# A change to a kernel

A Trainium2 kernel in raw Bass. Each change is traced through the code before it is run; then its result is given, and at the end why.

## The inputs

The reference program's inputs, by name, type and shape:

~~~text
x: float32 [2, 1024, 256]
ctx_1024: float32 [2, 154, 256]
mask_BxS2_bf1: bool [2, 154]
mask_Bx1xSxS2_if1: int32 [2, 1, 1024, 154]
L0_attn_W_DKV: float32 [256, 64]
L0_attn_W_UK: float32 [64, 256]
L0_attn_W_UV: float32 [64, 256]
L0_attn_W_UQ: float32 [256, 256]
L0_attn_W_O: float32 [256, 256]
L0_xattn_gm: float32 [256]
L0_xattn_bm: float32 [256]
L0_xattn_gl: float32 [256]
L0_xattn_bl: float32 [256]
L0_xattn_Wq: float32 [256, 1024]
L0_xattn_Wk: float32 [256, 1024]
L0_xattn_Wv: float32 [256, 1024]
L0_xattn_Wo: float32 [1024, 256]
L0_ffn_router_w: float32 [256, 8]
L0_ffn_router_b: float32 [8]
L0_ffn_expert_w: float32 [8, 256, 256]
L0_ffn_expert_b: float32 [8, 256]
L1_attn_Wqkv: float32 [768, 256]
L1_attn_bqkv: float32 [768]
L1_attn_Wproj: float32 [256, 256]
L1_attn_bproj: float32 [256]
L1_xattn_Wq: float32 [256, 256]
L1_xattn_bq: float32 [256]
L1_xattn_Wk: float32 [256, 256]
L1_xattn_bk: float32 [256]
L1_xattn_Wv: float32 [256, 256]
L1_xattn_bv: float32 [256]
L1_xattn_Wo: float32 [256, 256]
L1_xattn_bo: float32 [256]
L1_ffn_w_gate: int32 [768, 256]
L1_ffn_w_up: int32 [768, 256]
L1_ffn_w_down: int32 [256, 768]
L2_attn_in_proj_w: float32 [256, 1024]
L2_attn_conv_w: float32 [512, 4]
L2_attn_conv_b: float32 [512]
L2_attn_x_proj_w: float32 [512, 48]
L2_attn_dt_proj_w: float32 [16, 512]
L2_attn_dt_proj_b: float32 [512]
L2_attn_A_log: float32 [512, 16]
L2_attn_D: float32 [512]
L2_attn_out_proj_w: float32 [512, 256]
L2_attn_ln_g: float32 [256]
L2_attn_ln_b: float32 [256]
L2_attn_ff_w1: float32 [256, 1024]
L2_attn_ff_b1: float32 [1024]
L2_attn_ff_w2: float32 [1024, 256]
L2_attn_ff_b2: float32 [256]
L2_xattn_w_sim: float32 [768]
L2_xattn_b_sim: float32 [1]
L2_xattn_W_qv: float32 [1024, 256]
L2_xattn_b_qv: float32 [256]
L2_ffn_ln1_w: float32 [256]
L2_ffn_ln2_w: float32 [256]
L2_ffn_wq: float32 [256, 256]
L2_ffn_wk: float32 [256, 256]
L2_ffn_wv: float32 [256, 256]
L2_ffn_wo: float32 [256, 256]
L2_ffn_gate_w: float32 [8, 256]
L2_ffn_w1: float32 [8, 512, 256]
L2_ffn_w2: float32 [8, 256, 512]
L2_ffn_w3: float32 [8, 512, 256]
L3_attn_W_DQ: float32 [128, 16]
L3_attn_W_UQ: float32 [16, 128]
L3_attn_W_DKV: float32 [256, 16]
L3_attn_W_UKV: float32 [32, 256]
L3_attn_W_QR: float32 [64, 16]
L3_attn_W_KR: float32 [64, 16]
L3_attn_W_O: float32 [16, 16]
L3_attn_q_norm_w: float32 [16]
L3_attn_k_norm_w: float32 [16]
L3_xattn_Wq: float32 [256, 256]
L3_xattn_Wk: float32 [256, 256]
L3_xattn_Wv: float32 [256, 256]
L3_xattn_Wo: float32 [256, 256]
L3_xattn_bo: float32 [256]
L3_ffn_wq: float32 [256, 256]
L3_ffn_bq: float32 [256]
L3_ffn_wk: float32 [256, 256]
L3_ffn_bk: float32 [256]
L3_ffn_wv: float32 [256, 256]
L3_ffn_bv: float32 [256]
L3_ffn_wo: float32 [256, 256]
L3_ffn_bo: float32 [256]
L3_ffn_ln1_g: float32 [256]
L3_ffn_ln1_b: float32 [256]
L3_ffn_ln2_g: float32 [256]
L3_ffn_ln2_b: float32 [256]
L3_ffn_wr: float32 [256, 8]
L3_ffn_w1: float32 [8, 256, 1024]
L3_ffn_b1: float32 [8, 1024]
L3_ffn_w2: float32 [8, 1024, 256]
L3_ffn_b2: float32 [8, 256]
~~~

## The kernel

This version passes the check below. Parts that the changes do not touch are left out, as marked.

~~~python
from contextlib import ExitStack
import numpy as np
import concourse.bass as bass
from concourse import mybir
F32 = mybir.dt.float32
BF16 = mybir.dt.bfloat16
I32 = mybir.dt.int32
U8 = mybir.dt.uint8
ALU = mybir.AluOpType
ACT = mybir.ActivationFunctionType
AX = mybir.AxisListType
NEG = -1e30
BIG = 1e30
S = 1024
NT = 16
KC = 154
D = 256
# ... lines 18 to 24 left out
        self.seen = {}
    def after(self, toks):
        for sem, value in toks:
            if self.seen.get(sem.name, 0) < value:
                self.seen[sem.name] = value
                self.items.append(waiter(sem, value))
# ... lines 31 to 47 left out
def build(nc, ins, out, phases):
    ctx = ExitStack()
    with ctx:
# ... lines 51 to 53 left out
        ac = Lane(sem("s_act"))
        dv = Lane(sem("s_dve"))
        gp = Lane(sem("s_pool"))
        sp = Lane(sem("s_sp"))
# ... lines 58 to 60 left out
        PS = ctx.enter_context(nc.psum_tensor("PS", [128, 8, 512], F32))
        def view(off, dims, dt=F32, p0=0, p1=128):
            n = int(np.prod(dims))
            words = n if dt in (F32, I32) else n // 2
            ap = AR[p0:p1, off:off + words]
            if dt != F32:
                ap = ap.bitcast(dt)
            if len(dims) == 1:
                return ap
            names = "abcd"[:len(dims)]
            return ap.rearrange(f"p ({' '.join(names)}) -> p {' '.join(names)}",
                                **{k: v for k, v in zip(names, dims)})
# ... lines 73 to 75 left out
            def take(self, dims, dt=F32, p0=0, p1=128):
                n = int(np.prod(dims))
                words = n if dt in (F32, I32) else (n + 1) // 2
                off = self.at
                self.at += words
                assert self.at <= self.hi, (self.at, self.hi)
                return view(off, dims, dt, p0, p1)
# ... lines 83 to 87 left out
        scr = Heap(20500, TOT)
        X = fixed.take([NT, D])
        XNT = fixed.take([2, 2048])
        consts = fixed.take([840])
        ident = consts[:, 0:128]
        anti = consts[:, 128:256]
# ... lines 94 to 107 left out
        def mm(o, l, r, start, stop, w=(), inc=False, tile=None):
            if tile is None:
                return pe.put(lambda e: e.matmul(o, l, r, start=start, stop=stop), w, inc)
            return pe.put(lambda e: e.matmul(o, l, r, start=start, stop=stop, tile_position=tile), w, inc)
# ... lines 112 to 122 left out
        def tt(q, o, a, b, op, w=()):
            return q.put(lambda e: e.tensor_tensor(o, a, b, op), w)
        def ts(q, o, a, s1, s2, op0, op1, w=()):
            if op1 is None:
                return q.put(lambda e: e.tensor_scalar(o, a, s1, None, op0), w)
            return q.put(lambda e: e.tensor_scalar(o, a, s1, s2, op0, op1), w)
# ... lines 129 to 134 left out
        def cp(q, o, i, w=()):
            if q is ac:
                return act(o, i, ACT.Copy, w)
            return q.put(lambda e: e.tensor_copy(o, i), w)
        def fill(q, o, v, w=()):
            return q.put(lambda e: e.memset(o, v), w)
        def recip(o, i, w=()):
            return dv.put(lambda e: e.reciprocal(o, i), w)
        def dma(o, i, s, w=()):
            sp.after(w)
            sp.items.append(lambda e: e.dma_start(o, i).then_inc(s, 16))
# ... lines 146 to 151 left out
        pf = {b: [] for b in range(8)}
        turn = [0]
# ... lines 154 to 156 left out
        class Load:
# ... lines 158 to 160 left out
            def add(self, o, i, w=()):
                dma(o, i, self.sem, w)
                self.n += 16
            @property
            def ready(self):
# ... lines 166 to 183 left out
        def load_w(heap, name, parts=128, width=None, dt=F32):
# ... lines 185 to 187 left out
            half = (n + 1) // 2
# ... lines 189 to 194 left out
        def stats(src, n, heap, eps, rows=128, w=()):
# ... lines 196 to 211 left out
        def normalise(dst, src, mv, rs, i, rows=128, w=()):
            return ts(dv, dst, src, mv[0:rows, i, 0:1], rs[0:rows, i:i + 1], ALU.subtract, ALU.mult, w)
        def normalised(dst, src, heap, eps, w=()):
# ... lines 215 to 220 left out
            def root(g):
# ... lines 222 to 225 left out
                s_ = slice(4 * g, 4 * g + 4)
                t = ts(dv, sd[:, s_], mv[:, s_, 1], eps, None, ALU.add, None, [t2])
                roots[g] = act(sd[:, s_], sd[:, s_], ACT.Sqrt, [t])
            def scale(g):
                s_ = slice(4 * g, 4 * g + 4)
# ... lines 231 to 240 left out
        def to_T(src, dst, chunks, ready, idn=None, mul=None, add=None, banks=range(8), groups=4, order=None):
# ... lines 242 to 276 left out
        def rms_T(src, wcol, eps, keep=None):
            mark = scr.at
            sq = scr.take([2, D])
# ... lines 280 to 297 left out
        def add_proj(dst, lhs, nchunks, rhs, bias=None, tiles=range(NT), w=(), banks=range(8)):
            pe.after(w)
            n = 0
            toks = []
            for g in range(0, len(tiles), 2):
                b = banks[n % len(banks)]
                n += 1
                for k in range(2):
                    i = tiles[g + k]
                    o = PS[:, b, 256 * k:256 * k + 256]
                    for c in range(nchunks):
                        last = (c == nchunks - 1) and bias is None
                        t = mm(o, lhs(c, i), rhs(c), c == 0, last, pf[b], inc=(last and k == 1))
                    if bias is not None:
                        t = mm(o, ones[0:1, 0:128], bias, False, True, (), inc=(k == 1))
                i = tiles[g]
                v = dst[:, i:i + 2, :]
                t = tt(dv, v, PS[:, b, :].rearrange("p (k c) -> p k c", k=2), v, ALU.add, [t])
                pf[b] = [t]
                toks.append(t)
            return toks
        class Attention:
            def __init__(self, KV, causal, qkv, post=None, bound=None, bias=None):
                self.KV, self.causal, self.qkv, self.post, self.bound, self.bias = KV, causal, qkv, post, bound, bias
                self.qS = [scr.take([8, S], BF16) for _ in range(2)]
                kn = S if KV == S else 160
                self.kS = [scr.take([8, kn], BF16) for _ in range(2)]
                self.nk = (KV + 127) // 128
                self.vE = [scr.take([self.nk, 152]) for _ in range(2)]
                self.vh = [v[:, :, 0:136].rearrange("p t (h e) -> p t h e", e=17) for v in self.vE]
                self.P = [scr.take([2, 512]) for _ in range(2)]
# ... lines 329 to 336 left out
                self.ri = scr.take([4, 4, 1])
                for v in self.vE:
                    fill(gp, v, 0.0)
                for v in self.ST:
# ... lines 341 to 348 stand in the diff
                self.st_free = [[], [], []]
                self.r_free = [[], [], []]
                self.banks = [0, 1, 2, 3, 4, 5, 7]
                self.n_bank = 0
# ... lines 353 to 356 left out
            def prep(self, s):
                b, hh, par = s // 2, s % 2, s % 2
                self.seg_ready[par] = []
                if self.KV == S:
# ... lines 361 to 365 left out
                for t, rows, hq, hk in work:
                    st = {}
                    splits.append(lambda t=t, rows=rows, hq=hq, hk=hk, st=st: self.split(b, hh, par, t, rows, hq, hk, st))
                    turns.append([lambda t=t, rows=rows, st=st, z=z: self.turn(par, t, rows, z, st)
# ... lines 370 to 377 left out
            def split(self, b, hh, par, t, rows, hq, hk, st):
# ... lines 379 to 382 left out
                ps = PS[0:rows, bank, :]
                tok = self.qkv(b, hh, t, rows, hq, hk, ps, pf[bank])
                lo, hi = (0 if hq else 1), (2 if hk else 1)
# ... lines 386 to 438 left out
            def turn(self, par, t, rows, z, st):
                bank = self.bank()
                x = st["x"]
                pb = PS[:, bank, :].bitcast(BF16).rearrange("p (h n) -> p h n", h=8)
                for h in range(8):
                    tok = tr(pb[0:112, h, 0:rows], self.ST[x][0:rows, z, h, :], identb[0:rows, 0:rows],
                             st["done"] + pf[bank], inc=(h == 7))
                self.st_free[x] = self.st_free[x] + [tok]
                dst = (self.qS if z == 0 else self.kS)[par]
                e = cp(evac_lane(), dst[0:QM, :, 128 * t:128 * t + rows], pb[0:QM, :, 0:rows],
                       [tok] + self.seg_free[par])
                pf[bank] = [e]
                self.seg_ready[par].append(e)
            def max_pieces(self, s, g, qb, u):
# ... lines 453 to 456 left out
                KV = self.KV
# ... lines 458 to 498 left out
                def fin1():
# ... lines 500 to 502 left out
                    else:
                        t = ts(dv, self.nm, self.m2[:, :, :, 0], -1.0, None, ALU.mult, None, [t])
                    t = cp(dv, self.Mst[:, :, :, 0], self.nm, [t] + st_m["free"])
                    t = tt(dv, self.Mst[:, :, :, 1], self.nm, self.Mst[:, :, :, 0], ALU.subtract, [t])
                    st["m"] = t
                def fin2():
# ... lines 509 to 513 left out
                    st_m["free"] = [tok]
                    es = []
                    for j in range(4):
                        es.append(cp(dv, qS[QH:QM, 4 * g + j, 512 * qb:512 * qb + 512], pb[32 * j:32 * j + 2, 0:512],
                                     [tok] + self.seg_ready[par]))
                    pf[bank] = es
                    self.m_ready[u] = es
# ... lines 521 to 524 left out
            def exp_unit(self, s, g, qb, u, side):
                par, b, hh = s % 2, s // 2, s % 2
                qS, kS, vE = self.qS[par], self.kS[par], self.vE[par]
                nk = 4 * (qb + 1) if self.causal else self.nk
                q0 = 512 * qb
                steps = [(t, jj) for t in range(nk) for jj in range(2)]
                pend = None
                mw = self.m_ready[u]
                def pv(item):
# ... lines 534 to 541 stand in the diff
                last = None
                for n, (t, jj) in enumerate(steps):
                    rows = min(128, self.KV - 128 * t)
                    lo = 0
                    diag = self.causal and t >= 4 * qb
                    if diag:
                        lo = 128 * (t - 4 * qb)
                    pr = n % 2
                    for k in range(2):
                        h = 4 * g + 2 * jj + k
                        bank = 2 * pr + k
                        tok = mm(PS[0:rows, bank, lo:512], kS[0:QM, h, 128 * t:128 * t + rows], qS[0:QM, h, q0 + lo:q0 + 512],
                                 True, not diag, pf[bank] + mw, inc=(k == 1 and not diag))
                        if diag:
                            tok = mm(PS[0:rows, bank, lo:lo + 128], identb, maskT, False, True, (), inc=(k == 1))
                    v = PS[0:rows, 2 * pr:2 * pr + 2, lo:512]
                    if self.bound is not None:
                        bt = self.bound[1][0:rows, t, b * S + q0:b * S + q0 + 512]
                        tok = tt(dv, v, v, bc(bt.unsqueeze(1), [rows, 2, 512]), ALU.min, [tok])
                    e = act(self.P[pr][0:rows, :, lo:512], v, ACT.Exp, [tok] + self.p_free[pr], scale=0.25)
# ... lines 562 to 564 left out
                    if pend is not None:
                        pv(pend)
                    pend = (t, jj, rows, lo, pr, e)
                    side()
                last = pv(pend)
                w = cp(ac, self.Oc, PS[:, 6, :], [last] + self.oc_free)
# ... lines 571 to 585 left out
            def run(self):
# ... lines 587 to 598 left out
                for u, (s, g, qb) in enumerate(units):
# ... lines 600 to 603 left out
                    if u + 1 < len(units):
                        k = -(-len(pre) // max(1, 3 - u % 4))
                        own, pre = pre[:k], pre[k:]
                        mx = self.max_pieces(*units[u + 1], u + 1)
# ... lines 608 to 622 left out
                    nk = 4 * (qb + 1) if self.causal else self.nk
                    calls = 4 * nk - 1
                    at = [0, 0]
# ... lines 626 to 638 left out
        def project_T(O, wo, bias, dst):
            ready = {}
            def turn(k):
                ready[k] = []
                for c in range(2):
                    bk = (2 * k + c) % 4
                    for j in range(4):
                        t = tr(PS[:, bk, 128 * j:128 * j + 128], O[:, 4 * k + j, 128 * c:128 * c + 128], ident, pf[bk], inc=(j == 3))
                    t = cp(ac, XNT[:, c, 512 * k:512 * k + 512], PS[:, bk, :], [t])
                    pf[bk] = [t]
                    ready[k].append(t)
            turn(0)
            for k in range(4):
                if k + 1 < 4:
                    turn(k + 1)
                add_proj(dst, lambda c, i: XNT[:, c, 128 * i:128 * i + 128], 2, wo, bias, tiles=range(4 * k, 4 * k + 4),
                         w=ready[k], banks=(4 + 2 * (k % 2), 5 + 2 * (k % 2)))
        def add_bias(dst, bias):
            for k in range(4):
                v = dst[:, 4 * k:4 * k + 4, :]
                tt(gp, v, v, bc(bias.unsqueeze(1), [128, 4, D]), ALU.add)
        def plain_qkv(wq, wtok):
            def f(b, hh, t, rows, hq, hk, ps, w):
                pe.after([wtok])
                r0 = b * S + 128 * t
                tok = None
                if hq and hk:
                    src, lo, hi = (lambda c: XNT[:, c, r0:r0 + 128]), 0, 384
                elif hq:
                    src, lo, hi = (lambda c: XNT[:, c, r0:r0 + 128]), 0, 128
                else:
                    k0 = KC * b + 128 * t
                    src, lo, hi = (lambda c: ctxT[:, c, k0:k0 + rows]), 128, 384
                for c in range(2):
                    tok = mm(ps[:, lo:hi], src(c), wq(c, hh, lo, hi), c == 0, c == 1, w, inc=(c == 1))
                return tok
            return f
        def w_seg(wap):
            v = wap.rearrange("p (c s n) -> p c s n", c=2, s=2)
            return lambda c, hh, lo, hi: v[:, c, hh, lo:hi]
# ... lines 679 to 681 left out
        W = {}
        def load_0():
            WB[0].clear()
            W[0] = load_w(WB[0], "pk0")
# ... lines 686 to 700 stand in the diff
            for k in range(4):
                for c in range(2):
                    t = mm(PS[0:64, k, :], dkv[:, c, :], XNT[:, c, 512 * k:512 * k + 512], c == 0, c == 1, pf[k], inc=(c == 1))
                t = cp(evac_lane(), ckv[0:64, 512 * k:512 * k + 512], PS[0:64, k, :], [t])
# ... lines 705 to 707 left out
            out_proj(att, wo, None, X, wt)
# ... lines 709 to 714 left out
        def phase_1():
            (wa, ta), (wb, tb), _ = W[1]
            wq = wa[:, 0:2048].rearrange("p (c n) -> p c n", c=2)
# ... lines 718 to 723 left out
            KV = S + KC
            KR = 97
            qT = [scr.take([S]) for _ in range(4)]
            kT = [scr.take([KV]) for _ in range(4)]
            qB = [scr.take([S], BF16) for _ in range(4)]
            kB = [scr.take([KV], BF16) for _ in range(4)]
            for y in range(4):
                for v, w_ in ((qT, 0.0), (qB, 0.0), (kT, 1.0), (kB, 1.0)):
                    fill(gp, v[y][64:128], w_, [gp.now])
# ... lines 733 to 740 left out
            ct = scr.take([4, D])
            m8 = mk8.bitcast(U8)[0:1, 0:308]
            lm.add(m8, ins["mask8"])
            for b in range(2):
                lm.add(ct[:, 2 * b, :], ins["ctx"][b, 0:128, :])
                lm.add(ct[0:26, 2 * b + 1, :], ins["ctx"][b, 128:154, :])
            dv.after([lm.ready])
            ts(dv, mk[0:1, 0:308], m8, -1.0, -NEG, ALU.add, ALU.mult)
            for b in range(2):
                for z in range(2):
                    rows = 128 if z == 0 else 26
                    i = 2 * b + z
                    mv, rs = stats(lambda _, i=i, rows=rows: ct[0:rows, i, :], 1, scr, 1e-5, rows=rows)
                    t = normalise(ct[0:rows, i, :], ct[0:rows, i, :], mv, rs, 0, rows)
                    for c in range(2):
                        p = tr(PS[:, i, 128 * c:128 * c + rows], ct[0:rows, i, 128 * c:128 * c + 128], ident[0:rows, 0:rows],
                               [t] + pf[i], inc=(c == 1))
                    for c in range(2):
                        t = ts(dv, fT[:, c, KC * b + 128 * z:KC * b + 128 * z + rows], PS[:, i, 128 * c:128 * c + rows],
                               g[:, 2, c:c + 1], g[:, 3, c:c + 1], ALU.mult, ALU.add, [p])
                    pf[i] = [t]
            vE = scr.take([10, 8, 65])
            P = [scr.take([2, 512]) for _ in range(2)]
            O = scr.take([8, 512])
            OT = scr.take([2, 4, 128])
            Mst = scr.take([8, 65])
            m2 = scr.take([8, 3])
# ... lines 768 to 774 stand in the diff
                if t < 8:
                    return XNT[:, c, b * S + 128 * t:b * S + 128 * t + 128]
                lo = KC * b + 128 * (t - 8)
                return fT[:, c, lo:lo + (128 if t == 8 else 26)]
            kvrows = [128] * 9 + [26]
            st = {"p": [[], []], "oc": [], "free": [[], [], [], []], "mst": [], "o_free": [], "slot": 0}
            def proj(b, j, hds):
# ... lines 782 to 786 left out
                for z, k in ((0, 0), (1, 0), (1, 1), (1, 2), (0, 1)):
                    def piece(z=z, k=k):
                        n = 512 if k < 2 else KC
                        for c in range(2):
                            src = XNT[:, c, b * S + 512 * k:b * S + 512 * k + 512] if k < 2 else fT[:, c, KC * b:KC * b + KC]
                            tok = mm(PS[:, 7, 0:n], (wk if z else wq)[:, c, 128 * j:128 * j + 128], src, c == 0, c == 1, pf[7], inc=(c == 1))
                        F, H_ = (kT, kB) if z else (qT, qB)
                        for i in range(2):
                            y = ys[i]
                            s_ = slice(512 * k, 512 * k + n)
                            v = PS[64 * i:64 * i + 64, 7, 0:n]
                            ta = cp(dv, F[y][0:64, s_], v, [tok] + st["free"][y])
                            tb = cp(ac, H_[y][0:64, s_], F[y][0:64, s_], [ta] + st["free"][y])
                            w_ = [ta, tb]
                            if z == 1 and k == 2 and j < 2:
                                w_.append(cp(dv, F[y][96:97, s_], mk[0:1, KC * b:KC * b + KC], st["free"][y]))
                                w_.append(cp(dv, H_[y][96:97, s_], mk[0:1, KC * b:KC * b + KC], st["free"][y]))
# ... lines 804 to 807 left out
            def maxes(y, hd):
                pcs = []
                for qt in range(8):
                    for k in range(3):
                        def mx(qt=qt, k=k):
# ... lines 813 to 824 left out
                es = []
                for k in range(2):
                    def fin2(k=k):
                        for j in range(4):
                            tok = tr(PS[0:65, 7, 128 * j:128 * j + 128], Mst[:, 4 * k + j, :], ident, [hd["m"]] + pf[7], inc=(j == 3))
                        e = cp(dv, qT[y][64:65, 512 * k:512 * k + 512], PS[64:65, 7, :], [tok] + st["free"][y])
                        pf[7] = [e]
                        st["mst"] = [tok]
                        es.append(e)
                        hd["rdy"] = es + [x for v in hd["q"] + hd["k"] for x in v]
                    pcs.append(fin2)
                return pcs
            def v_half(b, hh, w):
                for t in range(10):
                    bank = 4 + t % 3
                    rows = kvrows[t]
                    for c in range(2):
                        tok = mm(PS[0:rows, bank, :], kvsrc(b, t, c), wv[:, c, 512 * hh:512 * hh + 512], c == 0, c == 1,
                                 pf[bank], inc=(c == 1))
                    e = cp(evac_lane(), vE[0:rows, t, :, 0:64], PS[0:rows, bank, :].rearrange("p (h d) -> p h d", h=8), [tok] + w)
# ... lines 845 to 847 left out
            def exp_head(h, y, hd, side):
                hl = h % 8
                steps = [(qb, pr) for qb in range(2) for pr in range(5)]
                pend = []
                late = []
                def pv():
# ... lines 854 to 861 stand in the diff
                        w = cp(ac, Oc[0:65, :], PS[0:65, 6, :], [tok] + st["oc"])
                        pf[6] = [w]
                        def finish():
# ... lines 865 to 870 left out
                            e = tt(dv, O[:, 4 * qb:4 * qb + 4, 64 * hl:64 * hl + 64], v4[:, :, 0:64], bc(ri, [128, 4, 64]),
# ... lines 872 to 874 left out
                for n, (qb, pr) in enumerate(steps):
                    px = n % 2
                    for k in range(2):
                        t = 2 * pr + k
                        rows = kvrows[t]
                        tok = mm(PS[0:rows, 2 * px + k, :], kT[y][0:KR, 128 * t:128 * t + rows],
                                 qT[y][0:KR, 512 * qb:512 * qb + 512], True, True, pf[2 * px + k] + hd["rdy"], inc=True)
                    if pr < 4:
                        e = [act(P[px], PS[:, 2 * px:2 * px + 2, :], ACT.Exp, [tok] + st["p"][px], scale=0.125)]
                    else:
                        e = [act(P[px][:, 0, :], PS[:, 2 * px, :], ACT.Exp, [tok] + st["p"][px], scale=0.125),
                             act(P[px][0:26, 1, :], PS[0:26, 2 * px + 1, :], ACT.Exp, [], scale=0.125)]
                    pf[2 * px] = e
                    pf[2 * px + 1] = e
                    side(2 * n, 2 * len(steps))
                    if pend:
                        pv()
                    pend.append((qb, pr, px, e))
# ... lines 893 to 903 left out
            for n, (b, h) in enumerate(order):
                hh = h // 8
# ... lines 906 to 911 left out
                if n + 1 < len(order):
                    mx = maxes((n + 1) % 4, hds[n + 1])
# ... lines 914 to 921 left out
                at = [0]
# ... lines 923 to 952 left out
        def softmax8(l, heap, w=()):
            mx = heap.take([NT])
# ... lines 955 to 963 left out
        def first_max(l, heap, w=()):
            mx = heap.take([NT])
# ... lines 966 to 987 left out
        def phase_2():
            w, wt = W[2]
# ... lines 990 to 1035 left out
        def phase_3():
            w, wt = W[3]
# ... lines 1038 to 1048 left out
            mx = [scr.take([2, 16]) for _ in range(2)]
# ... lines 1050 to 1054 left out
            for i in range(8):
                x = i % 2
                ts_ = []
                for b in range(2):
                    for z in range(2):
                        bank = 4 * x + 2 * b + z
                        lo, hi = (0, 512) if z == 0 else (512, 768)
# ... lines 1062 to 1089 left out
        def phase_4():
            w, wt = W[4]
            wq = w_seg(w[:, 0:1536])
# ... lines 1093 to 1106 left out
        def phase_5():
            wi, wt = W[5]
# ... lines 1109 to 1172 left out
        def phase_6():
# ... lines 1174 to 1176 left out
            at = [0]
            def part(n):
                v = wa[:, at[0]:at[0] + n]
                at[0] += n
                return v
            inp = part(2048).rearrange("p (c n) -> p c n", c=2)
            xpw = part(256).rearrange("p (c n) -> p c n", c=4)
            opw = part(1024).rearrange("p (c n) -> p c n", c=4)
            fw1 = part(2048).rearrange("p (c n) -> p c n", c=2)
            dtw = part(512)
            cw = part(16).rearrange("p (c n) -> p c n", c=4)
            cb = part(4)
            dtb = part(4)
            alog = part(64).rearrange("p (c n) -> p c n", c=4)
            Dc = part(4)
            lg = part(2)
            lb = part(2)
            fb1 = part(8)
            fb2 = part(256)
# ... lines 1196 to 1199 left out
            u = scr.take([4, S])
            de = scr.take([4, S])
            du = scr.take([4, S])
            dbl_at = scr.at
            dbl = scr.take([S])
            MO = scr.take([NT, D])
            da_at = scr.at
            dA = [scr.take([4, 512]) for _ in range(2)]
            dB = [scr.take([4, 512]) for _ in range(2)]
# ... lines 1209 to 1215 stand in the diff
            rbc = dB[1][:, 0, :]
# ... lines 1217 to 1222 stand in the diff
            def flipped_T(w):
                order = [7, 6, 5, 4, 3, 2, 1, 0, 15, 14, 13, 12, 11, 10, 9, 8]
                xn = view(da_at, [NT, D])
                done = normalised(xn, X, Heap(dbl_at, dbl_at + S), 1e-5)
                for k in range(4):
                    for c in range(2):
                        bank = 4 + (2 * k + c) % 4
                        for j in range(4):
                            i = order[4 * k + j]
                            t = mm(PS[:, bank, 128 * j:128 * j + 128], xn[:, i, 128 * c:128 * c + 128], anti, True, True, pf[bank] + [done[i]], inc=(j == 3))
                        t = cp(ac, XNT[:, c, 512 * k:512 * k + 512], PS[:, bank, :], [t] + w)
                        pf[bank] = [t]
                pe.after([t])
            def xz(b, chunk, half, bank):
                for c in range(2):
                    t = mm(PS[:, bank, :], inp[:, c, 128 * chunk:128 * chunk + 128],
                           XNT[:, c, b * S + 512 * half:b * S + 512 * half + 512], c == 0, c == 1, pf[bank], inc=(c == 1))
                return t
            def pre_a(sq, free):
                b = sq % 2
                z0 = [fill(dv, v[:, 0:3], 0.0, free) for v in xp]
                xpf = [free, free]
                silu = []
                for c in range(4):
                    x = c % 2
                    for half in range(2):
                        bank = 2 * x + half
                        t = xz(b, c, half, bank)
                        t = act(xp[x][:, 3 + 512 * half:515 + 512 * half], PS[:, bank, :], ACT.Copy, [t] + xpf[x])
                        pf[bank] = [t]
                    t = ts(dv, u[:, c, :], xp[x][:, 0:S], cw[:, c, 0:1], cb[:, c:c + 1], ALU.mult, ALU.add, [t] + z0)
                    for i in range(1, 4):
                        t = stt(u[:, c, :], xp[x][:, i:i + S], cw[:, c, i:i + 1], u[:, c, :], ALU.mult, ALU.add, [t])
# ... lines 1256 to 1266 stand in the diff
                    e = cp(ac, dbl[0:16, s_], PS[0:16, 4 + half, :], [p] + free)
                    ee.append(e)
                for half in range(2):
                    s_ = slice(512 * half, 512 * half + 512)
                    src = PS[32:64, 4 + half, :]
                    t1 = cp(dv, bcs[0:32, s_], src, [p, dv.now] + free)
                    t1 = tt(dv, rbc[0:32, 0:512], src, bcs[0:32, s_], ALU.subtract, [t1])
                    pf[4 + half] = [ee[half], t1]
                    t2 = cp(dv, bcs[32:64, s_], rbc[0:32, 0:512], [t1])
                    t2 = cp(dv, mid[0:32, 0:512], rbc[0:32, 0:512], [t1])
                    t2 = tt(dv, bcs[64:96, s_], rbc[0:32, 0:512], mid[0:32, 0:512], ALU.subtract, [t2])
                n = 0
                lasts = []
                for half in range(2):
                    s_ = slice(512 * half, 512 * half + 512)
# ... lines 1282 to 1301 stand in the diff
                n = 0
                es = []
                for half in range(2):
                    for c in range(4):
                        bank = n % 4
                        p = xz(b, 4 + c, half, bank)
                        a = act(dB[0][:, bank, :], PS[:, bank, :], ACT.Silu, [p, t] + szf[bank])
                        pf[bank] = [a]
                        s_ = slice(512 * half, 512 * half + 512)
                        e = tt(dv, du[:, c, s_], du[:, c, s_], dB[0][:, bank, :], ALU.mult, [a, t])
                        szf[bank] = [e]
# ... lines 1313 to 1341 stand in the diff
                def spread(k):
                    half, n = seq[k]
                    x = k % 2
                    s_ = slice(512 * half, 512 * half + 512)
                    pb = mm(PS[:, 4 + x, :], bc(eye3[0:96, n:n + 1], [96, 128]), bcs[0:96, s_], True, True, pf[4 + x], inc=True)
                    pc = mm(PS[:, 6 + x, :], bc(eye3[0:96, 16 + n:17 + n], [96, 128]), bcs[0:96, s_], True, True, pf[6 + x], inc=True)
                    for c in range(4):
                        a = act(dA[x][:, c, :], de[:, c, s_], ACT.Exp, dAf[x], scale=An[:, c, n:n + 1])
# ... lines 1350 to 1352 left out
                def bu(k):
                    half, n = seq[k]
                    x = k % 2
                    s_ = slice(512 * half, 512 * half + 512)
                    t = tt(dv, dB[x], du[:, :, s_], bc(PS[:, 4 + x, :].unsqueeze(1), [128, 4, 512]), ALU.mult, [made[k][0]] + dBf[x])
# ... lines 1358 to 1360 left out
                def ysum(k):
                    half, n = seq[k]
# ... lines 1363 to 1368 left out
                def out_half(half, y):
                    s_ = slice(512 * half, 512 * half + 512)
                    for c in range(4):
                        t = stt(du[:, c, s_], u[:, c, s_], Dc[:, c:c + 1], PS[:, c, :], ALU.mult, ALU.add, y + [dv.now])
# ... lines 1373 to 1376 left out
                for k, (half, n) in enumerate(seq):
                    x = k % 2
                    if k == 16:
                        y = ysum(15)
# ... lines 1381 to 1390 stand in the diff
                        t2 = dv.put(lambda e, c=c, x=x, ini=ini: e.tensor_tensor_scan(
                            out=h[x][:, c, :], data0=dA[x][:, c, :], data1=dB[x][:, c, :], initial=ini, op0=ALU.mult, op1=ALU.add),
                            [made[k][1]] + Bf[x] + hf[x][c // 2:c // 2 + 1])
                        if c % 2 == 1:
                            hw = []
                            c2 = slice(c - 1, c + 1)
                            if half == 0:
                                hw = [cp(gp, hl[:, n, c2], h[x][:, c2, 511], [t2])]
# ... lines 1399 to 1413 left out
                t = dv.now
                es = post_z(sq, t)
                if sq < 3:
# ... lines 1417 to 1426 stand in the diff
            st_at = scr.at
            layer_norm_T(src=MO, keep=xn, mul=lambda c: lg[:, c:c + 1], add=lambda c: lb[:, c:c + 1])
            scr.at = st_at
            add_bias(X, fb2)
# ... lines 1431 to 1434 left out
            pend = None
            def down(item):
                x, k, hr = item
                add_proj(X, lambda c, i: hT[x][:, c, 128 * (i - 4 * k):128 * (i - 4 * k) + 128], 8, lambda c: fw2[:, c, :],
                         None, tiles=range(4 * k, 4 * k + 4), w=hr, banks=(4, 5, 6, 7))
                hTf[x] = [pe.now]
            for k in range(4):
# ... lines 1442 to 1451 left out
                if pend is not None:
                    down(pend)
                pend = (x, k, hr)
            down(pend)
        def load_7():
            WB[1].clear()
            W[7] = load_w(WB[1], "pk7")
        def phase_7():
# ... lines 1460 to 1469 stand in the diff
            XN = scr.take([NT, D])
            layer_norm_T(keep=XN)
            HQ = scr.take([NT, D])
# ... lines 1473 to 1480 left out
            PT = [scr.take([2, 128]) for _ in range(2)]
            ml = scr.take([2])
            M = scr.take([2])
            e_ = scr.take([NT])
# ... lines 1485 to 1492 stand in the diff
                p = mm(PS[0:1, 0, 0:308], ws[:, 1, c:c + 1], ctxT[:, c, :], c == 0, c == 1, pf[0], inc=(c == 1))
            t = ts(dv, rr[0:1, :], PS[0:1, 0, 0:308], row[0:1, 256:257], None, ALU.add, None, [p, t])
            pf[0] = [t]
# ... lines 1496 to 1498 left out
            for i in range(NT):
# ... lines 1500 to 1509 left out
                p = tr(PS[0:26, bk + 1, 128:256], Pm[x][:, 128:154], ident, (), inc=True)
                pfree[x] = [p]
                e1 = cp(ac, PT[x][:, 0, :], PS[:, bk + 1, 0:128], [p] + ptfree[x])
# ... lines 1513 to 1519 stand in the diff
            t = red(ml, nm.rearrange("p (b t) -> p b t", b=2), ALU.min, [dv.now], neg=True)
            t = gp.put(lambda e: e.partition_all_reduce(M, ml, 128, bass.bass_isa.ReduceOp.max), [t])
            t = ts(dv, M, M, -1.0, None, ALU.mult, None, [t])
# ... lines 1523 to 1535 left out
            for b in range(2):
                for c in range(2):
                    t2 = stt(w4[:, b, c, :], wq[:, 6 + c, :], hc[:, b, c:c + 1], wq[:, c, :], ALU.mult, ALU.add, [t])
            barrier()
            to_T(lambda i, c: HQ[:, i, 128 * c:128 * c + 128], lambda c, k: hqT[:, c, 512 * k:512 * k + 512], 2, lambda i: [])
            barrier()
            tt(gp, prod[:, 0, :], XNT[:, 0, :], hqT[:, 0, :], ALU.mult)
            tt(dv, prod[:, 1, :], XNT[:, 1, :], hqT[:, 1, :], ALU.mult)
            barrier()
# ... lines 1545 to 1551 stand in the diff
            l2 = heap.take([NT, 8])
            t = stt(l2, oh1, NEG, l, ALU.mult, ALU.add, [t])
            oh2, t = first_max(l2, heap, [t])
            return oh1, oh2, l2, t
# ... lines 1556 to 1558 left out
        def add_H(H):
            for k in range(4):
                v = X[:, 4 * k:4 * k + 4, :]
                tt([dv, gp][k % 2], v, v, H[:, 4 * k:4 * k + 4, :], ALU.add, [q.now for q in (dv, gp)])
        def phase_8():
            w, wt = W[8]
# ... lines 1565 to 1567 left out
            sp.after([fill(gp, zt, 0.0)])
            zero_rows(xg8, 6144, zt)
            zero_done = zeros.ready
# ... lines 1571 to 1574 left out
            for q in lanes:
                q.after([wt])
            att = Attention(S, False, plain_qkv(w_seg(w[:, 0:1536]), wt))
# ... lines 1578 to 1595 left out
            tmp = scr.take([NT, 8])
# ... lines 1597 to 1677 left out
            pend = None
            nb = 0
            for j in range(NTL):
# ... lines 1681 to 1708 left out
                pend = (j, w2, hr)
# ... lines 1710 to 1714 left out
        def phase_9():
            w, wt = W[9]
# ... lines 1717 to 1728 left out
            def qkv(b, hh, t, rows, hq, hk, ps, w):
                r0 = b * S + 128 * t
# ... lines 1731 to 1739 left out
            sq = [att.P[0][:, x, :].rearrange("p (s n) -> p s n", s=2) for x in range(2)]
# ... lines 1741 to 1784 left out
        def phase_10():
            w, wt = W[10]
            b1 = scr.take([NT, KC])
            bT = scr.take([2, 2048])
            row = scr.take([256])
            ld = Load("d_p10")
# ... lines 1791 to 1821 left out
        def phase_11():
            w, wt = W[11]
# ... lines 1824 to 1828 left out
            row = scr.take([1024])
            ld = Load("d_p11")
# ... lines 1831 to 1871 left out
            tmp = scr.take([NT, 8])
# ... lines 1873 to 1944 left out
            pend = None
            for e in range(8):
# ... lines 1947 to 1976 left out
                pend = (e, w2, b2, hr)
# ... lines 1978 to 2055 left out
        lo = Load("d_out")
# ... lines 2057 to 2090 left out
def every(v):
    v = np.asarray(v).reshape(1, -1)
    return np.broadcast_to(v, (128, v.shape[1]))
# ... lines 2094 to 2098 left out
    return np.stack([np.asarray(a).reshape(2, 128) for a in (bq, bk, bv)], 1).reshape(1, 768)
def cat(*a):
    return np.ascontiguousarray(np.concatenate(a, axis=1))
# ... lines 2102 to 2116 left out
def layout(I):
# ... lines 2118 to 2122 left out
    o["ctxT"] = ch(ctx.reshape(308, 256).T)
    o["mask8"] = np.ascontiguousarray(I["mask_BxS2_bf1"]).view(np.uint8).reshape(1, 308)
    o["mask32"] = np.asarray(I["mask_Bx1xSxS2_if1"])
    a = {k[8:]: np.asarray(v) for k, v in I.items() if k.startswith("L0_attn_")}
    ukv = np.stack([a["W_UK"].reshape(64, 2, 128), a["W_UV"].reshape(64, 2, 128)], 2).reshape(64, 512)
    o["pk0"] = cat(ch(a["W_DKV"]), pad_rows(ukv), ch(a["W_UQ"]), ch(a["W_O"]))
# ... lines 2129 to 2132 left out
    o["pk2"] = cat(ch(a["expert_w"].transpose(1, 0, 2).reshape(256, 2048)), ch(a["router_w"]), every(a["router_b"]))
# ... lines 2134 to 2136 left out
    o["pk3r"] = every(np.concatenate([a["bqkv"], a["bproj"]]))
    a = {k[9:]: np.asarray(v) for k, v in I.items() if k.startswith("L1_xattn_")}
    o["pk4"] = cat(seg(a["Wq"].T, a["Wk"].T, a["Wv"].T), ch(a["Wo"].T))
    o["pk4r"] = every(cat(seg_row(a["bq"], a["bk"], a["bv"]), a["bo"].reshape(1, 256)))
    a = {k[7:]: np.asarray(v) for k, v in I.items() if k.startswith("L1_ffn_")}
    o["pk5"] = cat(ch(a["w_gate"].T), ch(a["w_up"].T), ch(a["w_down"].T))
    a = {k[8:]: np.asarray(v) for k, v in I.items() if k.startswith("L2_attn_")}
    o["pk6"] = cat(ch(a["in_proj_w"]), ch(np.concatenate([a["x_proj_w"][:, 0:16], np.zeros((512, 16), np.float32), a["x_proj_w"][:, 16:48]], 1)), ch(a["out_proj_w"]), ch(a["ff_w1"]), pad_rows(a["dt_proj_w"]), ch(a["conv_w"]),
                   cols(a["conv_b"]), cols(a["dt_proj_b"]), ch(a["A_log"]), cols(a["D"]), cols(a["ln_g"]), cols(a["ln_b"]), cols(a["ff_b1"]),
                   every(a["ff_b2"]))
# ... lines 2147 to 2153 stand in the diff
    a = {k[8:]: np.asarray(v) for k, v in I.items() if k.startswith("L3_attn_")}
    o["pk9"] = cat(a["W_DQ"], np.ascontiguousarray(a["W_UQ"].T), ch(a["W_DKV"]), ch(a["W_UKV"].T), pad_rows(a["W_KR"]), pad_rows(a["W_QR"]),
                   pad_rows(a["W_O"].T), every(a["q_norm_w"]), every(a["k_norm_w"]))
    a = {k[9:]: np.asarray(v) for k, v in I.items() if k.startswith("L3_xattn_")}
    o["pk10"] = cat(seg(a["Wq"].T, a["Wk"].T, a["Wv"].T), ch(a["Wo"].T))
    o["pk10r"] = every(a["bo"])
    a = {k[7:]: np.asarray(v) for k, v in I.items() if k.startswith("L3_ffn_")}
    o["pk11"] = cat(seg(a["wq"], a["wk"], a["wv"]), ch(a["wo"]), cols(a["ln1_g"]), cols(a["ln1_b"]), cols(a["ln2_g"]), cols(a["ln2_b"]),
                    ch(a["wr"]))
    o["pk11r"] = every(cat(seg_row(a["bq"], a["bk"], a["bv"]), a["bo"].reshape(1, 256)))
    o["pk11e"] = np.stack([cat(ch(a["w1"][e]), cols(a["b1"][e]), ch(a["w2"][e]), every(a["b2"][e])) for e in range(8)])
# ... lines 2165 to 2178 left out
~~~

## The check

Each version is built for the chip and then run in the instruction-level simulator with its race detector on. The run must end, and the outputs must be finite and agree with the reference within bounds. A version can fail by a data race, a semaphore race, a deadlock, NaN or inf, wrong values, a read of memory that it has not written, or a refusal by the build. The simulator fills memory that was never written with NaN and refuses most reads of bytes that still belong to an earlier tile.

## Change 1, to the kernel above

~~~diff
--- before.py
+++ after.py
@@ -341,8 +341,11 @@
                     fill(gp, v, 0.0)
                 fill(gp, self.Mst, 0.0)
                 g = gp.now
+                full, part = KV // 128, KV % 128
                 for v in self.vh:
-                    fill(gp, v[:, :, :, 16:17], 1.0, [g])
+                    fill(gp, v[:, 0:full, :, 16:17], 1.0, [g])
+                    if part:
+                        fill(gp, v[0:part, full, :, 16:17], 1.0, [g])
                 for v in self.ST:
                     fill(gp, v[:, 1, :, QH:QM], 1.0, [g])
                 self.ready0 = gp.now
@@ -534,8 +537,8 @@
                     t, jj, rows, lo, par2, tok = item
                     for k in range(2):
                         j = 2 * jj + k
-                        x = mm(PS[32 * j:32 * j + 32, 6, lo:512], vE[0:rows, t, 17 * (4 * g + j):17 * (4 * g + j) + 32],
-                               self.P[par2][0:rows, k, lo:512], t == 0, t == nk - 1, [tok] + (pf[6] if t == 0 else []),
+                        x = mm(PS[32 * j:32 * j + 32, 6, lo:512], vE[:, t, 17 * (4 * g + j):17 * (4 * g + j) + 32],
+                               self.P[par2][:, k, lo:512], t == 0, t == nk - 1, [tok] + (pf[6] if t == 0 else []),
                                inc=(k == 1), tile=(0, 32 * j))
                     self.p_free[par2] = [x]
                     return x
@@ -686,15 +689,16 @@
         def phase_0():
             w, wt = W[0]
             dkv = w[:, 0:128].rearrange("p (c n) -> p c n", c=2)
-            ukv = w[0:64, 128:640].rearrange("p (s n) -> p s n", s=2)
+            ukv = w[:, 128:640].rearrange("p (s n) -> p s n", s=2)
             uq = w[:, 640:1152].rearrange("p (c n) -> p c n", c=2)
             wo = w_rows(w[:, 1152:1664])
             ckv = scr.take([2048])
+            fill(dv, ckv[64:128], 0.0)
             def qkv(b, hh, t, rows, hq, hk, ps, w):
                 r0 = b * S + 128 * t
                 for c in range(2):
                     mm(ps[:, 0:128], XNT[:, c, r0:r0 + 128], uq[:, c, 128 * hh:128 * hh + 128], c == 0, c == 1, w)
-                return mm(ps[:, 128:384], ckv[0:64, r0:r0 + 128], ukv[:, hh, :], True, True, (), inc=True)
+                return mm(ps[:, 128:384], ckv[:, r0:r0 + 128], ukv[:, hh, :], True, True, (), inc=True)
             att = Attention(S, True, qkv)
             layer_norm_T(keep=att.O)
             pe.after([wt])
@@ -768,7 +772,9 @@
             nm = scr.take([8])
             Oc = scr.take([512])
             ri = scr.take([4, 1])
-            fill(gp, vE[:, :, :, 64:65], 1.0, [gp.now])
+            fill(gp, vE[:, 9], 0.0, [gp.now])
+            fill(gp, vE[:, 0:9, :, 64:65], 1.0, [gp.now])
+            fill(gp, vE[0:26, 9, :, 64:65], 1.0, [gp.now])
             fill(gp, Mst, 0.0, [gp.now])
             barrier()
             def kvsrc(b, t, c):
@@ -854,8 +860,7 @@
                     qb, pr, px, toks = pend.pop(0)
                     for k in range(2):
                         t = 2 * pr + k
-                        rows = kvrows[t]
-                        tok = mm(PS[0:65, 6, :], vE[0:rows, t, hl, :], P[px][0:rows, k, :], t == 0, t == 9,
+                        tok = mm(PS[0:65, 6, :], vE[:, t, hl, :], P[px][:, k, :], t == 0, t == 9,
                                  toks + v_rdy + (pf[6] if t == 0 else []), inc=(k == 1))
                     st["p"][px] = [tok]
                     if pr == 4:
@@ -1209,7 +1214,9 @@
             Cs = [scr.take([512]) for _ in range(3)]
             bcs = scr.take([S], BF16)
             eye3 = scr.take([32], BF16)
+            h_at = scr.at
             h = [scr.take([4, 512]) for _ in range(2)]
+            mx = view(h_at, [4, S])
             xp = [h[k].rearrange("p a b -> p (a b)")[:, 0:1027] for k in range(2)]
             hl = scr.take([16, 4])
             An = scr.take([4, 16])
@@ -1217,6 +1224,7 @@
             mid = dB[1][:, 1, 0:256].bitcast(BF16)
             for k in range(3):
                 cp(dv, eye3[32 * k:32 * k + 32, :], ident[0:32, 0:32])
+            zd = fill(dv, dbl, 0.0)
             t = act(An, alog, ACT.Exp)
             ts(dv, An, An, -1.0, None, ALU.mult, None, [t])
             barrier()
@@ -1256,11 +1264,12 @@
                     xpf[x] = [t]
                     silu.append(t)
                 return [act(u[:, c, :], u[:, c, :], ACT.Silu, [silu[c]]) for c in range(4)]
-            def pre_b(sq, ready, free):
+            def pre_b(sq, ready, free, between=None):
                 for c in range(4):
                     for half in range(2):
                         p = mm(PS[0:64, 4 + half, :], xpw[:, c, :], u[:, c, 512 * half:512 * half + 512], c == 0, c == 3,
                                (pf[4 + half] if c == 0 else []) + [ready[c]], inc=(c == 3))
+                n = 0
                 ee = []
                 for half in range(2):
                     s_ = slice(512 * half, 512 * half + 512)
@@ -1282,20 +1291,24 @@
                     for c in range(4):
                         bank = n % 4
                         n += 1
-                        p = mm(PS[:, bank, :], dtw[0:16, 128 * c:128 * c + 128], dbl[0:16, s_], True, True, pf[bank] + [ee[half]], inc=True)
+                        p = mm(PS[:, bank, :], dtw[:, 128 * c:128 * c + 128], dbl[:, s_], True, True, pf[bank] + [ee[half]], inc=True)
                         a = act(de[:, c, s_], PS[:, bank, :], ACT.Abs, [p] + free, bias=dtb[:, c:c + 1])
-                        m = ts(dv, du[:, c, s_], PS[:, bank, :], dtb[:, c:c + 1], 0.0, ALU.add, ALU.max, [p, a] + free)
+                        m = ts(dv, mx[:, c, s_], PS[:, bank, :], dtb[:, c:c + 1], 0.0, ALU.add, ALU.max, [p, a] + free)
                         pf[bank] = [a, m]
                     lasts.append((a, m))
                 hs = [slice(0, 512), slice(512, 1024)]
                 ts_ = [act(de[:, :, hs[z]], de[:, :, hs[z]], ACT.Exp, [lasts[z][0]], scale=-1.0) for z in range(2)]
                 ts_ = [act(de[:, :, hs[z]], de[:, :, hs[z]], ACT.Ln, [ts_[z]], bias=ones[:, 0:1]) for z in range(2)]
+                if between is not None:
+                    between()
                 def add(z):
-                    return tt(dv, de[:, :, hs[z]], de[:, :, hs[z]], du[:, :, hs[z]], ALU.add, [ts_[z], lasts[z][1]])
+                    return tt(dv, de[:, :, hs[z]], de[:, :, hs[z]], mx[:, :, hs[z]], ALU.add, [ts_[z], lasts[z][1]])
                 def mul(z, t):
-                    return tt(dv, du[:, :, hs[z]], de[:, :, hs[z]], u[:, :, hs[z]], ALU.mult, [t])
-                ac.after([mul(0, add(0))])
-                return add, mul
+                    return tt(dv, du[:, :, hs[z]], de[:, :, hs[z]], u[:, :, hs[z]], ALU.mult, t)
+                ac.after([add(0)])
+                ac.after([add(1)])
+                mul(0, [pe.now, dv.now])
+                return mul
             def post_z(sq, t):
                 b = sq % 2
                 szf = [[], [], [], []]
@@ -1313,29 +1326,38 @@
                         n += 1
                     es.append(e)
                 return es
-            def post_o(sq, es):
+            def post_o(sq, es, tiles, q):
                 b = sq % 2
-                tf = [[], []]
-                for i in range(8):
+                pend = None
+                def turn(item):
+                    i, t = item
+                    x = i % 2
+                    p = mm(PS[:, 6 + x, 0:256], anti, tmp[x], True, True, pf[6 + x] + [t], inc=True)
+                    tf[x] = [p]
+                    o = MO[:, 8 * b + 7 - i, :]
+                    t = tt(dv, o, o, PS[:, 6 + x, 0:256], ALU.add, [p])
+                    pf[6 + x] = [t]
+                tmp = [dA[0][:, x, 0:256] for x in range(2)]
+                for i in tiles:
                     bank = 4 + i % 2
                     for c in range(4):
                         p = mm(PS[:, bank, 0:256], du[:, c, 128 * i:128 * i + 128], opw[:, c, :], c == 0, c == 3, pf[bank] + [es[i // 4]], inc=(c == 3))
                     if sq < 2:
-                        t = cp(ac, MO[:, 8 * b + i, :], PS[:, bank, 0:256], [p])
+                        t = cp(q, MO[:, 8 * b + i, :], PS[:, bank, 0:256], [p])
                         pf[bank] = [t]
                     else:
-                        tmp = dA[0][:, i % 2, 0:256]
-                        t = cp(ac, tmp, PS[:, bank, 0:256], [p] + tf[i % 2])
+                        t = cp(q, tmp[i % 2], PS[:, bank, 0:256], [p] + tf[i % 2])
                         pf[bank] = [t]
-                        p = mm(PS[:, 6 + i % 2, 0:256], anti, tmp, True, True, pf[6 + i % 2] + [t], inc=True)
-                        tf[i % 2] = [p]
-                        o = MO[:, 8 * b + 7 - i, :]
-                        t = tt(dv, o, o, PS[:, 6 + i % 2, 0:256], ALU.add, [p])
-                        pf[6 + i % 2] = [t]
-            second = pre_b(0, pre_a(0, []), [])
+                        if pend is not None:
+                            turn(pend)
+                        pend = (i, t)
+                if pend is not None:
+                    turn(pend)
+            tf = [[], []]
+            second = pre_b(0, pre_a(0, []), [zd])
             for sq in range(4):
                 barrier()
-                add1, mul1 = second
+                mul1 = second
                 seq = [(half, n) for half in range(2) for n in range(16)]
                 dAf, dBf, hf, cf, Bf = [[], []], [[], []], [[], []], [[], [], []], [[], []]
                 made = {}
@@ -1381,10 +1403,8 @@
                         hf[1] = y
                         out_half(0, y)
                         bu(16)
-                    if k == 2:
-                        ac.after([add1(1)])
-                    if k == 6:
-                        mul1(1, dv.now)
+                    if k == 3:
+                        mul1(1, [dv.now])
                     g = []
                     for c in range(4):
                         ini = 0.0 if half == 0 else hl[:, n, c:c + 1]
@@ -1417,10 +1437,10 @@
                     if sq == 1:
                         flipped_T([pe.now])
                     silu = pre_a(sq + 1, [t])
-                    post_o(sq, es)
-                    second = pre_b(sq + 1, silu, [pe.now])
+                    post_o(sq, es, range(0, 4), ac)
+                    second = pre_b(sq + 1, silu, [pe.now], lambda sq=sq, es=es: post_o(sq, es, range(4, 8), dv))
                 else:
-                    post_o(sq, es)
+                    post_o(sq, es, range(8), ac)
                     barrier()
             scr.at = scr.lo
             xn = scr.take([NT, D])
@@ -1460,10 +1480,11 @@
             w, wt = W[7]
             wq = w[:, 0:2048].rearrange("p (k n) -> p k n", k=8)
             ws = w[:, 2048:2054].rearrange("p (z c) -> p z c", z=3)
-            row = scr.take([260], F32, 0, 1)
+            row = scr.take([260])
             ct = scr.take([4, D])
             ld = Load("d_p7")
             ld.add(row[:, 0:257], ins["pk7r"])
+            sp.after([fill(gp, ct, 0.0)])
             for b in range(2):
                 ld.add(ct[:, 2 * b, :], ins["ctx"][b, 0:128, :])
                 ld.add(ct[0:26, 2 * b + 1, :], ins["ctx"][b, 128:154, :])
@@ -1485,8 +1506,11 @@
             hc = scr.take([2, 2])
             sr = scr.take([2])
             w4 = scr.take([2, 2, D])
+            for x in range(2):
+                fill(gp, PT[x], 0.0)
             for q in lanes:
-                q.after([wt, ld.ready])
+                q.after([wt, ld.ready, gp.now])
+            add_bias(X, row[:, 0:256])
             for c in range(2):
                 t = ts(dv, d3[:, c, :], ctxT[:, c, :], ws[:, 2, c:c + 1], ws[:, 0, c:c + 1], ALU.mult, ALU.add)
             for c in range(2):
@@ -1513,7 +1537,7 @@
                 e2 = cp(ac, PT[x][0:26, 1, :], PS[0:26, bk + 1, 128:256], [])
                 pf[bk + 1] = [e2]
                 mm(PS[:, bk + 2, 0:256], PT[x][:, 0, :], ct[:, 2 * b, :], True, False, [e2] + pf[bk + 2])
-                p = mm(PS[:, bk + 2, 0:256], PT[x][0:26, 1, :], ct[0:26, 2 * b + 1, :], False, True, (), inc=True)
+                p = mm(PS[:, bk + 2, 0:256], PT[x][:, 1, :], ct[:, 2 * b + 1, :], False, True, (), inc=True)
                 ptfree[x] = [p]
                 t = ts(dv, HQ[:, i, :], PS[:, bk + 2, 0:256], ri[:, i:i + 1], None, ALU.mult, None, [p, r])
                 pf[bk + 2] = [t]
@@ -1545,7 +1569,7 @@
             def lhs(c, i):
                 return [XNT, hqT, prod][c // 2][:, c % 2, 128 * i:128 * i + 128]
             for b in range(2):
-                add_proj(X, lhs, 6, lambda c, b=b: w4[:, b, c, :] if c < 2 else wq[:, c, :], row[0:1, 0:256],
+                add_proj(X, lhs, 6, lambda c, b=b: w4[:, b, c, :] if c < 2 else wq[:, c, :], None,
                          tiles=range(8 * b, 8 * b + 8))
         def top2(l, heap, t):
             oh1, t = first_max(l, heap, [t])
@@ -2147,7 +2171,7 @@
     o["pk6b"] = ch(a["ff_w2"])
     a = {k[9:]: np.asarray(v) for k, v in I.items() if k.startswith("L2_xattn_")}
     o["pk7"] = cat(ch(a["W_qv"]), cols(a["w_sim"]))
-    o["pk7r"] = np.concatenate([a["b_qv"], a["b_sim"]]).reshape(1, 257)
+    o["pk7r"] = every(np.concatenate([a["b_qv"], a["b_sim"]]))
     a = {k[7:]: np.asarray(v) for k, v in I.items() if k.startswith("L2_ffn_")}
     o["pk8"] = cat(seg(a["wq"].T, a["wk"].T, a["wv"].T), ch(a["wo"].T), cols(a["ln1_w"]), cols(a["ln2_w"]), ch(a["gate_w"].T))
     o["pk8e"] = np.stack([cat(ch(a["w1"][e].T), ch(a["w3"][e].T), ch(a["w2"][e].T)) for e in range(8)])
~~~

### Trace

**Step 1. Hunks in order.**
1. `Attention.__init__`: the ones column of `vh` is filled only for rows holding keys.
2. `exp_unit.pv`: all 128 rows of `vE` and `P` are read, into bank 6.
3. `phase_0`: `ukv` and `ckv` go to 128 rows, with a dv fill of `ckv[64:128]`.
4. `phase_1` setup: `vE` tile 9 is zeroed and its ones go to 26 rows.
5. `exp_head.pv`: 128-row reads of `vE` and `P`.
6. `phase_6` buffers: `mx` aliases both `h` tiles; `dbl` is zeroed, token `zd`.
7. `pre_b`: 128-row `dtw`/`dbl`, max into `mx`, a `between` call, both adds early.
8. `post_o`: a tile range, a chosen lane, the `anti` matmul delayed by one tile, `tf` shared.
9. Scan loop and callers: `mul1` at k=3, `post_o` split in two.
10. `phase_7`: `row` on 128 partitions, `ct` and `PT` zeroed, bias added by gp, 128-row second matmul, layout `every`.

**Step 2. Hunks 1 and 2.** For KV=1024, full=8 and part=0. For KV=154, full=1 and part=26, so `v[0:26, 1, :, 16:17]` is set after `[g]`, the count following the zero fills. Are rows 26..127 of `P` ever unwritten or non-finite? The steps are n=0 (t0,jj0,pr0), n=1 (t0,jj1,pr1), n=2 (t1,jj0,pr0), n=3 (t1,jj1,pr1). Each `P[pr]` receives 128 rows of exponentials at t=0 before t=1 writes 26, so stale rows are finite and meet zero rows of `vE`. The pv wait on the later ACT token covers the earlier ACT write, ACT being strict FIFO. The last stationary slice starts at 17*7=119 and ends at 151, inside 152. The body of `split` that writes V is left out.

**Step 3. Hunk 3.** `cat` joins `pad_rows(ukv)` to 128-row pieces, so the weight has 128 rows; the pad value is unprinted. `fill(dv, ckv[64:128], 0.0)` is the only printed writer of the upper half, and evacuations write `ckv[0:64]`. Does PE wait for the fill? It carries no token to PE, but `normalise` is a later dv instruction, and the transposes that make XNT consume its result, so PE has passed a higher dv count.

**Step 4. Hunks 4 and 5.** The three gp fills of `vE` are chained: the second waits `[gp.now]` after the zero fill, and the third waits after the second. `v_half` writes `vE[0:26, 9, :, 0:64]`, so rows 26..127 stay zero. For `P`: n=4 (qb0, pr4) has px=0, whose slot k=1 was filled on 128 rows at n=0 and n=2. n=9 has px=1, filled at n=5 and n=7. The stale values are finite exponentials. The removed `rows` has no other printed use in `pv`.

**Step 5. Hunk 6 aliasing.** `h` is two takes of 2048 words, and `mx` spans 4096 words from `h_at`. `xp[0]` is words 0..1026 and `xp[1]` words 2048..3074, both under `mx`. Can `mx` overwrite `xp` before the convolution reads it? Each `m` waits p. That PE chain waits `ready[c]`, the Silu, which waits `silu[c]`, the last dv read of `xp`; the chain dv, ACT, PE, dv closes it. Words of `h` outside `xp` were read in the scan, and `free=[pe.now]` plus p cover the PE readers; lines 1399 to 1413 are left out.

**Step 6. `dbl`.** `zd` precedes the first dbl copy through `free=[zd]`, and a barrier. At sq=1, `flipped_T` uses `Heap(dbl_at, dbl_at + S)` for statistics, so rows 16..127 are no longer zero. Does that spoil the 128-row product? The values are finite means and reciprocal roots, and `dtw` comes from `pad_rows(a["dt_proj_w"])`; with zero padding the product is zero. PE waits `done[i]` for all sixteen tiles before later matmuls.

**Step 7. `du`.** The first half of `post_o` reads tiles 0..3. `pre_b` no longer writes `du`, then `between()` reads tiles 4..7. `mul(0, [pe.now, dv.now])` follows on dv, and each tile's c=3 matmul increments, so `pe.now` covers those reads, and `dv.now` covers both adds. At k=3, `mul1(1, [dv.now])` writes the other half after the barrier, and `bu(16)` needs it only by k=16. The two `ac.after` lines put each half of `de` behind its add before Exp reads it.

**Step 8. `post_o`.** For sq=2: i=0 writes `tmp[0]`; i=1 writes `tmp[1]`, then `turn(0)` sets `tf[0]`; i=2 waits `tf[0]`. The flush turns tile 3. The dv half starts at i=4, waiting `tf[0]` from tile 2. Banks 4/5 and 6/7 pass through `pf`. `tf` is defined before the first call and only its items are assigned. No wait names a token issued later, so no cycle appears.

**Step 9. `phase_7` zeroing.** `sp.after([fill(gp, ct, 0.0)])` orders the fill before the `ct` loads. The `PT` fills precede `q.after([wt, ld.ready, gp.now])`, so ACT writes and PE reads come later. Rows 26..127 of both operands of the second matmul are zero. `row` still takes 260 words, and `every` gives (128, 257).

**Step 10. `add_bias(X, row[:, 0:256])`.** Four gp read-modify-writes of X carry no waits of their own. `layer_norm_T(keep=XN)` has just read X, with statistics and `normalise` on dv. Is gp behind dv? The printed waits are `wt`, `ld.ready` and gp's own count, none of which is a dv token. The Trainium skill's overview page says engines run in parallel and unsynchronised access to one memory is a real hazard. The bodies of `layer_norm_T` and `to_T`, and lines 1473 to 1480, are left out, so a closing barrier can be neither confirmed nor denied. `phase_6` also calls `add_bias` straight after `layer_norm_T`, but there the source is MO. On the later side the barriers before `add_proj` order gp's writes before dv's reads.

**Step 11. Bias.** With bias `None`, `last` is true at c=5, and the increment falls on k=1. The sum is X + bias + projection, as before apart from order.

**Step 12. Weighing.** Padded contractions, the `mx` alias and the `du` split show no fault on printed lines. The riskiest new access is gp's write of X in `phase_7`: if unseen code does not hold gp behind dv, a data race is met there first. No printed line proves the fault, and `add_bias` taking no wait argument suggests callers stand at a synchronised point. The forecast is a narrow pass, with a data race as the alternative.

Verdict before the run: it passes the check (chance of passing: 57 in 100).

### Result

The version passed the check.

## Why change 1 passed

A near version failed with a data race:

~~~text
RaceCondition: Serialization hazard (Pool instruction with Q7 core 0 writing SBUF partitions 64-79 then Pool instruction with Q7 core 4 writing SBUF partitions 64-79): the earlier instruction is Pool instruction #5 and engine Pool is only synchronized with Pool instructions through #4 when the current instruction issues; two Q7 cores both reading, or both writing, the same 16 SBUF partitions at the same time can corrupt data and hang the Pool engine (seen on trn2 hardware). Make the Pool engine wait for the earlier instruction's completion before it issues the current one.
Earlier instruction:
[cut]
~~~

From that version to this one:

~~~diff
--- before.py
+++ after.py
@@ -694,5 +694,5 @@
             wo = w_rows(w[:, 1152:1664])
             ckv = scr.take([2048])
-            fill(gp, ckv[64:128], 0.0)
+            fill(dv, ckv[64:128], 0.0)
             def qkv(b, hh, t, rows, hq, hk, ps, w):
                 r0 = b * S + 128 * t
~~~

One place where this change could break was the choice of engine for `fill(dv, ckv[64:128], 0.0)`. In the near version it was `fill(gp, ckv[64:128], 0.0)`. Counted from the operand's start partition, Q7 core 0 then writes partitions 64-79, exactly as the message says of the earlier instruction.

`Attention(S, True, qkv)` follows, and its `fill(gp, v, 0.0)` starts at partition 0, so core 4 writes partitions 64-79. No wait is printed on that fill. It is likely the later instruction, but the message's pair is cut and some lines of `__init__` are left out. The two tiles need not share a byte: the message's rule is that two cores must not write the same 16 partitions at the same time. The Trainium skill's page on the GPSIMD engine adds that consecutive Pool instructions are no barrier between cores.

On dv the fill involves no Q7 core, which removes the pair. The change's other new Pool fills start at partition 0. Phase 1's fills of `v[y][64:128]` wait on `[gp.now]`, and so does the new `fill(gp, vE[:, 9], 0.0, [gp.now])`.

The run, with the race detector on, reported nothing. That does not settle chip behaviour.

The trace in hindsight. The forecast was right. Step 3 came nearest to the deciding line, but asked only whether PE waits for the dv fill. It never asked why the fill is not on gp, and step 4 checked the chained gp fills without mapping Q7 cores to partitions, so the real risk went unexamined.

Step 3's ordering rested on the unprinted body of `layer_norm_T`. Steps 2, 5 and 10 named left-out lines of their own. The pass settles step 10's doubt for the simulator: gp's `add_bias(X, row[:, 0:256])` raised no race there. It also shows that the finite stale values of steps 2, 4 and 6 did no harm in this run.

To carry over. When a change adds a Pool fill that starts at a partition other than 0, map its Q7 cores from that start and check that a completion wait separates it from neighbouring Pool instructions whose other cores write the same 16 partitions, even in different tiles.
